# A change to a kernel

A Trainium2 kernel in raw Bass. Each change is traced through the code before it is run; then its result is given, and at the end why.

## The inputs

The reference program's inputs, by name, type and shape:

~~~text
x: float32 [8, 512, 512]
ctx_512: float32 [8, 64, 128]
L0_xattn_Wq: float32 [512, 512]
L0_xattn_Wkv_expand: float32 [1024, 128]
L0_xattn_Wout: float32 [512, 512]
L0_ffn_router_w: float32 [8, 512]
L0_ffn_wg: float32 [8, 512, 256]
L0_ffn_wu: float32 [8, 512, 256]
L0_ffn_wd: float32 [8, 256, 512]
L0_ffn_sg_w: float32 [512, 256]
L0_ffn_sg_b: float32 [256]
L0_ffn_su_w: float32 [512, 256]
L0_ffn_su_b: float32 [256]
L0_ffn_sd_w: float32 [256, 512]
L0_ffn_sd_b: float32 [512]
~~~

## The kernel

This version passes the check below. Parts that the changes do not touch are left out, as marked.

~~~python
import concourse.bass as bass
from concourse import mybir
from contextlib import ExitStack
F32 = mybir.dt.float32
F16 = mybir.dt.float16
I32 = mybir.dt.int32
U32 = mybir.dt.uint32
ALU = mybir.AluOpType
ACT = mybir.ActivationFunctionType
AX = mybir.AxisListType
P = 128
B, S, H = 8, 512, 512
NH, HD = 16, 32
SK, L = 64, 128
E, I = 8, 256
C = H // P
CI = I // P
PAIRS = NH // 2
HPC = P // HD
TPB = S // P
T = B * S // P
TOKENS = T * P
SLOTS = 2 * T + E - 1
VW = HD + 1
ROW = H + E
EPS = 1e-5
BIG = 3.4e38
FAR = 8192.0
TINY = 2.0 ** -50
SCALE = float(HD) ** -0.5
GU = C * 2 * I
WE = GU + CI * H
PIECE = 512
PIECES = WE // PIECE
W_UP = 2.0 ** 14
X_UP = 2.0 ** 11
P_UP = 2.0 ** 14
KV_UP = 2.0 ** 6
Q_DOWN = 2.0 ** -20
XW = 1.0 / (X_UP * W_UP)
M_CTX, M_WK, M_WV, M_WQ, M_WO, M_GU, M_DOWN, M_BIAS, M_R = range(9)
N_MAG = 9
MAGS = N_MAG - M_WO
(S_K, S_V, S_EXP, S_X1, S_GU, S_HID, S_BASE, S_R, S_TMP, S_TMP2) = range(10)
N_SC = 10
def xattn_moe(nc, x, ctxT, wqT, wkT, wvT, woT, routerT, experts, shared, sh_b, sd_b, out):
    xn_dram = nc.dram_tensor("normed_tokens", [TOKENS, ROW], F32, kind="Internal").ap()
    mag_dram = nc.dram_tensor("magnitudes", [E * P * 3], F32, kind="Internal").ap()
    stack = ExitStack()
    with stack:
        def sb(name, shape, dt=F32):
            return stack.enter_context(nc.sbuf_tensor(name, shape, dt))
        def sem(name):
            return stack.enter_context(nc.semaphore(name))
# ... lines 55 to 71 left out
        k_all, v_all, k_bd, v_bd = [kv_store[:, sum(sizes[:n]):sum(sizes[:n + 1])].bitcast(F16) for n in range(4)]
        k_all = k_all.rearrange("p (v c k) -> p v c k", v=2, c=C)
        v_all = v_all.rearrange("p (v b r d) -> p v b r d", v=2, b=B, r=PAIRS)
        k_bd = k_bd.rearrange("p (v c h k) -> p v c h k", v=2, c=C, h=HPC)
        v_bd = v_bd.rearrange("p (v r h w) -> p v r h w", v=2, r=PAIRS, h=2)
# ... lines 77 to 88 left out
        inv2 = sb("inv2", [P, N_MAG])
        sc = sb("sc", [P, N_SC])
        emag = sb("emag", [P, 3])
        emax = sb("emax", [P, 3])
        epow = sb("epow", [P, E, 2])
        einv = sb("einv", [P, E, 2])
        esc = sb("esc", [P, 2])
        x_in = sb("x_in", [P, 4, ROW])
        xn1 = sb("xn1", [P, H])
        xn1T = sb("xn1T", [P, 2, C, P], F16)
        qT = sb("qT", [P, 2, C, P], F16)
        probs = sb("probs", [P, NH, SK])
        probsT = sb("probsT", [P, 2, PAIRS, P], F16)
# ... lines 102 to 110 left out
        piece = sb("piece", [P, PIECE])
# ... lines 112 to 116 left out
        head_max = sb("head_max", [P, NH])
        logits = sb("logits", [P, T, E])
        TE = T * E
        def scratch(n):
            return kv_store[:, n * TE:(n + 1) * TE]
# ... lines 122 to 129 left out
        SE = SLOTS * E
# ... lines 131 to 153 left out
        psum = stack.enter_context(nc.psum_tensor("psum", [P, 8, 512], F32))
        def bank(n, k=1):
            return psum[:, n:n + k, :].rearrange("p n w -> p (n w)")
        def flat(t4):
            return t4.rearrange("p c q -> p (c q)")
# ... lines 159 to 165 left out
        k_mm, k_hi, k_split, v_mm, v_hi, v_split, k_bd_ready, v_bd_ready = [sem(n) for n in (
            "k_mm", "k_hi", "k_split", "v_mm", "v_hi", "v_split", "k_bd_ready", "v_bd_ready")]
        expert_in, e_mags, e_mags_stored, e_mags_back, e_chain, e_scales_ready, piece_hi, piece_split = [
            sem(n) for n in ("expert_in", "e_mags", "e_mags_stored", "e_mags_back", "e_chain", "e_scales_ready",
                             "piece_hi", "piece_split")]
# ... lines 171 to 175 left out
        ln_rstd = [sem("ln1_rstd"), sem("ln2_rstd")]
        xn1_ready, xn1T_mm, xn1T_hi, xn1T_ready, q_mm, qT_hi, qT_ready = [sem(n) for n in (
            "xn1_ready", "xn1T_mm", "xn1T_hi", "xn1T_ready", "q_mm", "qT_hi", "qT_ready")]
        scores_mm, masked, max_ready, shifted, probs_ready = [sem(n) for n in (
            "scores_mm", "masked", "max_ready", "shifted", "probs_ready")]
        probsT_mm, probsT_hi, probsT_ready, av_mm, recip_ready, attn_ready = [sem(n) for n in (
            "probsT_mm", "probsT_hi", "probsT_ready", "av_mm", "recip_ready", "attn_ready")]
# ... lines 183 to 201 left out
        def live(tile):
            return not isinstance(tile, int) or 0 <= tile < T
        def wait(eng, semaphore, value):
            if not isinstance(value, int) or value > 0:
                eng.wait_ge(semaphore, value)
        def plain(eng):
            eng.sem_inc(waits_met, 1)
        def over_tiles(eng, step, behind):
            for b in range(2):
                for j in range(TPB):
                    step(b, j)
            with eng.Fori(2, B) as b:
                for j in range(TPB):
                    step(b, j)
            for j in range(behind):
                step(B + j // TPB, j % TPB)
        def elive(tile):
            return not isinstance(tile, int) or 0 <= tile < SLOTS
        def over_list(eng, step, behind):
            for j in range(4):
                step(0, j)
            with eng.Fori(1, SLOTS // 4) as q:
                for j in range(4):
                    step(q, j)
            for j in range(SLOTS % 4 + behind):
                step(SLOTS // 4 + j // 4, j % 4)
        def found(e):
            return None if isinstance(e, int) and not 0 <= e < E else e
        def pieces_at(b, j):
            n = {3: 0, 0: 2, 1: 4}.get(j)
            e = found(b + (j - 3) // TPB)
            return None if n is None or e is None else (e, n)
        def raw_piece(e, k):
            return exp_raw[:, bass.ds(e * WE + k * PIECE, PIECE)]
        def split_piece(e, v, k):
            return w_exp[:, bass.ds(e, 1), v, k * PIECE:(k + 1) * PIECE].rearrange("p o w -> p (o w)")
        def value_parts(v, b, h):
            rows = slice(SK * h, SK * h + SK)
            at = (4 + b) % 8
            return v_all[rows, v, b:b + 4, :, :], psum[rows, at:at + 4, :].rearrange(
                "p b (r h d) -> p b r h d", h=2, d=HD)[:, :, :, h, :]
        block = stack.enter_context(nc.Block())
        @block.sync
        def _(sp):
            def load_x(b, j):
                tile = TPB * b + j
                wait(sp, x1_ready, tile - 3)
                sp.dma_start(x_in[:, j, 0:H], x[bass.ds(tile * P, P), :]).then_inc(x_loaded[j], 16)
            def load_expert(e):
                sp.dma_start(exp_raw[:, bass.ds(e * WE, WE)],
                             experts[:, bass.ds(e, 1), :].rearrange("p o w -> p (o w)")).then_inc(expert_in, 16)
            def through_dram(e):
                here = mag_dram[bass.ds(e * P * 3, P * 3)]
                sp.wait_ge(e_mags, 3 * (e + 1))
                sp.dma_start(here.rearrange("(p n) -> p n", n=3), emag[:, :]).then_inc(e_mags_stored, 16)
                sp.wait_ge(e_mags_stored, 16 * (e + 1))
                sp.dma_start(mag_rows[:, :], here.partition_broadcast(P)).then_inc(e_mags_back, 16)
            def step(b, j):
                tile = TPB * b + j
                t4 = tile - 4
                if live(tile + 1) and not (isinstance(b, int) and (b, j) == (0, 0)):
                    load_x(*((b, j + 1) if j < 3 else (b + 1, 0)))
                if live(t4):
                    sp.wait_ge(logits_ready, 2 * (t4 + 1))
                    sp.dma_start(xn_dram[bass.ds(t4 * P, P), :], xn2[:, j % 2, :]).then_inc(xn2_stored[j % 2], 16)
                e = found(b + 1)
                if j == 0 and isinstance(b, int) and b == 2:
                    sp.wait_ge(wsh_split, 3)
                    sp.wait_ge(wo_split, 1)
                    sp.wait_ge(wq_split, 1)
                    sp.wait_ge(k_split, 1)
                    sp.wait_ge(v_split, 4)
                if j == 0 and e is not None:
                    sp.wait_ge(expert_in, 16 * e)
                    load_expert(e)
                if live(t4):
                    sp.wait_ge(base_ready, t4 + 1)
                    sp.dma_start(out[bass.ds(t4 * P, P), :], base).then_inc(base_stored, 16)
                if j == 2 and found(b) is not None:
                    through_dram(b)
# ... lines 282 to 305 left out
        def _(pool):
# ... lines 307 to 312 left out
            pool.affine_select(out=mask[:, :], in_=mask[:, :], compare_op=ALU.is_ge, fill=-BIG, base=0,
                               pattern=[[-1, SK]], channel_multiplier=1).then_inc(const_ready, 1)
            pool.memset(ones_rows[:, :], 1.0).then_inc(const_ready, 1)
            pool.memset(bd_flat, 0.0).then_inc(kv_zeroed, 1)
            pool.wait_ge(kv_zeroed, 1)
            pool.wait_ge(const_ready, 3)
            for h in range(2):
                pool.memset(v_bd[SK * h:SK * h + SK, 0, :, h, HD:VW], 1.0).then_inc(kv_zeroed, 1)
            pool.wait_ge(kv_zeroed, 3)
            def inv_std(which, tile):
                pool.wait_ge(ln_var[which], tile + 1)
                plain(pool)
                pool.tensor_scalar(rstd[:, which, 0:1], moments[:, which, 1:2], EPS, None, ALU.add).then_inc(ln_eps[which], 1)
                pool.wait_ge(ln_eps[which], tile + 1)
                pool.tensor_tensor(rstd[:, which, 1:2], rstd[:, which, 0:1], minus_half[:, :],
                                   ALU.pow).then_inc(ln_pow[which], 1)
                pool.wait_ge(ln_pow[which], tile + 1)
                plain(pool)
                pool.tensor_scalar(rstd[:, which, 2:3], moments[:, which, 0:1], -1.0, rstd[:, which, 1:2],
                                   ALU.mult, ALU.mult).then_inc(ln_rstd[which], 1)
            def low_piece(e, k):
                pool.wait_ge(piece_hi, 2 * (e * PIECES + k + 1))
                plain(pool)
                pool.tensor_tensor(split_piece(e, 1, k), piece[:, :], split_piece(e, 0, k),
                                   ALU.subtract).then_inc(piece_split, 1)
            def step(b, j):
                tile = TPB * b + j
                t3 = tile - 3
                pieces = pieces_at(b, j)
                if live(t3):
                    inv_std(1, t3)
                if live(tile):
                    inv_std(0, tile)
                if pieces:
                    low_piece(*pieces)
                if j == 0 and live(tile):
                    wait(pool, scores_mm, tile)
                    if isinstance(b, int) and b == 0:
                        pool.wait_ge(k_split, 1)
                    if pieces:
                        pool.wait_ge(piece_split, pieces[0] * PIECES + pieces[1] + 1)
                    else:
                        pool.wait_ge(ln_rstd[0], tile + 1)
                    for h in range(HPC):
                        rows = slice(HD * h, HD * h + HD)
                        if h == 0:
                            plain(pool)
                        pool.tensor_copy(k_bd[rows, :, :, h, :], k_all[rows, :, :, bass.ds(b * SK, SK)]
                                         ).then_inc(k_bd_ready, 1)
                    pool.wait_ge(k_bd_ready, HPC * (b + 1))
                    plain(pool)
                if j == 1 and live(tile):
                    wait(pool, av_mm, tile - 1)
                    if isinstance(b, int) and b == 0:
                        pool.wait_ge(v_split, 4)
                    if pieces:
                        pool.wait_ge(piece_split, pieces[0] * PIECES + pieces[1] + 1)
                    else:
                        pool.wait_ge(ln_rstd[0], tile + 1)
                    for h in range(2):
                        rows = slice(SK * h, SK * h + SK)
                        if h == 0:
                            plain(pool)
                        pool.tensor_copy(v_bd[rows, :, :, h, 0:HD],
                                         v_all[rows, :, bass.ds(b, 1), :, :].rearrange("p v o r d -> p v (o r) d")
                                         ).then_inc(v_bd_ready, 1)
                    pool.wait_ge(v_bd_ready, 2 * (b + 1))
                    plain(pool)
                if live(t3):
                    pool.wait_ge(gu_ready, t3 + 1)
                    pool.tensor_tensor(gate_up[:, I:2 * I], gate_up[:, 0:I], gate_up[:, I:2 * I], ALU.mult).then_inc(gu_prod, 1)
                    wait(pool, base_stored, 16 * t3)
                    if isinstance(t3, int) and t3 == 0:
                        pool.wait_ge(bias_in, 32)
                    pool.tensor_tensor(base, x1, sd_bias[:, :], ALU.add).then_inc(x1b_ready, 1)
                if pieces:
                    low_piece(pieces[0], pieces[1] + 1)
                if isinstance(b, int) and (b, j) == (0, 1):
                    for n, (a, z) in enumerate(((0, GU), (GU, WE))):
                        pool.wait_ge(wsh_scaled, n + 1)
                        pool.tensor_tensor(w_sh[:, 1, a:z], sh_raw[:, a:z], w_sh[:, 0, a:z], ALU.subtract).then_inc(wsh_split, 1)
            over_tiles(pool, step, 4)
            pool.wait_ge(av_mm, T)
            pool.wait_ge(xn1T_mm, T)
            pool.wait_ge(x1_ready, T)
# ... lines 398 to 402 left out
            def iota(dst, pattern, base_value, per_partition):
                pool.iota(dst, pattern=pattern, base=base_value, channel_multiplier=per_partition,
                          allow_small_or_imprecise_dtypes=True).then_inc(route_const, 1)
# ... lines 406 to 413 left out
            def hot_lows(quad):
                if not isinstance(quad, int):
                    pool.wait_ge(hot_lo1_ready, 4 * quad)
                    plain(pool)
                pool.tensor_copy(lo_now, lo_places[:, bass.ds(4 * quad, 4)]).then_inc(lo_set, 1)
                pool.wait_ge(lo_set, quad + 1)
                for i in range(4):
                    if not isinstance(quad, int):
                        pool.wait_ge(hot_used, 8 * quad + (2 * i - 6))
                    plain(pool)
                    pool.tensor_scalar(hot_lo[:, 2 * i + 1, :], iota_p, lo_now[:, i:i + 1], None, ALU.is_equal
                                       ).then_inc(hot_lo1_ready, 1)
# ... lines 426 to 433 left out
            def gather(tile, ring):
                wait(pool, y_w_ready, tile - 3)
                plain(pool)
                pool.tensor_copy(gather_now[:, ring:ring + 1], gather_at[:, bass.ds(tile, 1)]).then_inc(gather_set, 1)
                pool.wait_ge(gather_set, tile + 1)
                plain(pool)
                pool.indirect_dma_start(x_in[:, ring, :], None, xn_dram,
                                        bass.IndirectOffsetOnAxis(gather_now[:, ring:ring + 1], 0)
                                        ).then_inc(gathered[ring], 16)
            def add(tile, ring):
                plain(pool)
                pool.tensor_copy(add_now[:, ring:ring + 1], add_at[:, bass.ds(tile, 1)]).then_inc(add_set, 1)
                pool.wait_ge(add_set, tile + 1)
                pool.wait_ge(y_ready, tile + 1)
                wait(pool, y_added, 16 * tile)
                plain(pool)
                pool.indirect_dma_start(out, bass.IndirectOffsetOnAxis(add_now[:, ring:ring + 1], 0),
                                        y[:, ring, :], None, bounds_check=TOKENS - 1, oob_is_err=False,
                                        compute_op=ALU.add).then_inc(y_added, 16)
# ... lines 453 to 466 left out
        def _(act):
            def copy(dst, src, scale, done):
                act.activation(dst, src, ACT.Copy, scale=scale).then_inc(done, 1)
            def first_weights():
                act.wait_ge(scales_ready, 1)
                act.wait_ge(k_mm, 1)
                copy(k_all[:, 0, :, :].rearrange("p c k -> p (c k)"), bank(0, 4), sc[:, S_K:S_K + 1], k_hi)
                copy(w_q[:, 0, :], wq_raw, sc[:, S_TMP:S_TMP + 1], wq_hi)
                for b in (0, 4):
                    act.wait_ge(v_mm, b + 4)
                    for h in range(2):
                        copy(*value_parts(0, b, h), sc[SK * h:SK * h + SK, S_V:S_V + 1], v_hi)
            def more_weights():
                act.wait_ge(wo_in, 16)
                act.wait_ge(wsh_in, 32)
                act.wait_ge(scales_ready, 2)
                copy(w_o[:, 0, :], wo_raw, inv2[:, M_WO:M_WO + 1], wo_hi)
                copy(w_sh[:, 0, 0:GU], sh_raw[:, 0:GU], inv2[:, M_GU:M_GU + 1], wsh_hi)
                copy(w_sh[:, 0, GU:WE], sh_raw[:, GU:WE], inv2[:, M_DOWN:M_DOWN + 1], wsh_hi)
                copy(w_r[:, 0, :], r_raw, inv2[:, M_R:M_R + 1], wsh_hi)
                for n, (a, z, m) in enumerate(((0, GU, M_GU), (GU, WE, M_DOWN))):
                    act.wait_ge(wsh_hi, n + 1)
                    copy(sh_raw[:, a:z], sh_raw[:, a:z], inv2[:, m:m + 1], wsh_scaled)
            def high_piece(e, k):
                which = 0 if k < GU // PIECE else 1
                act.wait_ge(e_scales_ready, e + 1)
                wait(act, piece_split, e * PIECES + k)
                plain(act)
                copy(split_piece(e, 0, k), raw_piece(e, k), esc[:, which:which + 1], piece_hi)
                copy(piece[:, :], raw_piece(e, k), esc[:, which:which + 1], piece_hi)
            def step(b, j):
                tile = TPB * b + j
                t1, t2, t3, t4 = [tile - n for n in range(1, 5)]
                pieces = pieces_at(b, j)
                if live(t4):
                    act.wait_ge(hidT_mm, t4 + 1)
                    copy(flat(hidT[:, 0, :, :]), psum[:, 4, 0:I], sc[:, S_HID:S_HID + 1], hidT_hi)
                    copy(logits[:, bass.ds(t4, 1), :], psum[:, 4, I:I + E], sc[:, S_R:S_R + 1], logits_ready)
                    copy(xn2[:, j % 2, H:ROW], psum[:, 4, I:I + E], sc[:, S_R:S_R + 1], logits_ready)
                if live(t2):
                    act.wait_ge(probsT_mm, t2 + 1)
                    for n in range(2):
                        copy(probsT[:, 0, 4 * n:4 * n + 4, :], bank(n), P_UP, probsT_hi)
                if live(t3):
                    act.wait_ge(ln_rstd[1], t3 + 1)
                    wait(act, xn2_stored[(j + 1) % 2], 16 * (TPB // 2 * b + (j - 3) // 2))
                    act.activation(xn2[:, (j + 1) % 2, 0:H], x1, ACT.Identity, bias=rstd[:, 1, 2:3],
                                   scale=rstd[:, 1, 1:2]).then_inc(xn2_ready, 1)
                if live(t1):
                    act.wait_ge(q_mm, t1 + 1)
                    copy(flat(qT[:, 0, :, :]), bank(5), Q_DOWN, qT_hi)
                if pieces:
                    high_piece(*pieces)
                if live(t3):
                    act.wait_ge(xn2T_mm, t3 + 1)
                    copy(flat(xn2T[:, 0, :, :]), bank(6), X_UP, xn2T_hi)
                if live(tile):
                    act.wait_ge(ln_rstd[0], tile + 1)
                    act.activation(xn1[:, :], x_in[:, j, 0:H], ACT.Identity, bias=rstd[:, 0, 2:3],
                                   scale=rstd[:, 0, 1:2]).then_inc(xn1_ready, 1)
                if live(t2):
                    act.wait_ge(attnT_mm, t2 + 1)
                    copy(flat(attnT[:, 0, :, :]), bank(4), 1.0, attnT_hi)
                if pieces:
                    high_piece(pieces[0], pieces[1] + 1)
                if live(t1):
                    act.wait_ge(shifted, t1 + 1)
                    act.activation(probs[:, :, :], probs[:, :, :], ACT.Exp, scale=sc[:, S_EXP:S_EXP + 1]).then_inc(probs_ready, 1)
                if live(tile):
                    act.wait_ge(xn1T_mm, tile + 1)
                    copy(flat(xn1T[:, 0, :, :]), bank(7), X_UP, xn1T_hi)
                if live(t3):
                    act.wait_ge(gu_ready, t3 + 1)
                    act.activation(hid[:, :], gate_up[:, 0:I], ACT.Tanh, scale=0.5).then_inc(tanh_ready, 1)
                if isinstance(b, int) and (b, j) == (0, 0):
                    first_weights()
                if isinstance(b, int) and (b, j) == (0, 1):
                    more_weights()
            over_tiles(act, step, 4)
            def estep(q, j):
                t = 4 * q + j
                if elive(t - 2):
                    act.wait_ge(ehidT_mm, t - 1)
# ... lines 550 to 561 left out
        def _(dve):
            links = [0]
            def link(ins):
                links[0] += 1
                ins.then_inc(scale_chain, 1)
                dve.wait_ge(scale_chain, links[0])
            def magnitude(col, src):
                dve.tensor_reduce(mags[:, col:col + 1], src, AX.X, ALU.max, apply_absolute_value=True).then_inc(mags_ready, 1)
            def powers(a, z, group):
                n = z - a
                dve.wait_ge(mags_turned, group)
                link(dve.tensor_reduce(mag_max[0:n, group - 1:group], psum[0:n, 6, 0:P], AX.X, ALU.max))
                dve.tensor_scalar(mag_diag[0:n, group - 1, 0:n], ident[0:n, 0:n], mag_max[0:n, group - 1:group], None,
                                  ALU.mult).then_inc(diag_ready, 1)
                dve.wait_ge(mags_spread, group)
                link(dve.tensor_scalar(maxima[:, a:z], psum[:, 6, P:P + n], TINY, None, ALU.max))
                link(dve.tensor_scalar(pow2[:, a:z].bitcast(I32), maxima[:, a:z].bitcast(I32), 0x7F800000, None,
                                       ALU.bitwise_and))
                link(dve.tensor_scalar(inv2[:, a:z].bitcast(I32), pow2[:, a:z].bitcast(I32), -1.0, float(0x7F000000),
                                       ALU.mult, ALU.add))
            def col(table, n):
                return table[:, n:n + 1]
            def low(dst, src, scale, high, done):
                dve.scalar_tensor_tensor(dst, src, scale, high, ALU.mult, ALU.subtract).then_inc(done, 1)
            def first_weights():
                dve.wait_ge(ctx_in, 64)
                magnitude(M_CTX, staged[0])
                magnitude(M_WK, wk_sb)
                magnitude(M_WV, wv_sb)
                dve.wait_ge(wq_in, 16)
                magnitude(M_WQ, wq_raw)
                powers(0, M_WO, 1)
                link(dve.tensor_scalar(col(sc, S_TMP), col(inv2, M_WQ), W_UP, None, ALU.mult))
                link(dve.tensor_scalar(col(sc, S_K), col(inv2, M_WK), col(inv2, M_CTX), KV_UP, ALU.mult, ALU.mult))
                link(dve.tensor_scalar(col(sc, S_V), col(inv2, M_WV), col(inv2, M_CTX), KV_UP, ALU.mult, ALU.mult))
                link(dve.tensor_scalar(col(sc, S_EXP), col(pow2, M_WK), col(pow2, M_CTX), SCALE * XW / (Q_DOWN * KV_UP),
                                       ALU.mult, ALU.mult))
                dve.tensor_scalar(col(sc, S_EXP), col(sc, S_EXP), col(pow2, M_WQ), None, ALU.mult).then_inc(scales_ready, 1)
                dve.wait_ge(k_hi, 1)
                low(k_all[:, 1, :, :].rearrange("p c k -> p (c k)"), bank(0, 4), col(sc, S_K),
                    k_all[:, 0, :, :].rearrange("p c k -> p (c k)"), k_split)
                for n, b in enumerate((0, 4)):
                    for h in range(2):
                        dve.wait_ge(v_hi, 2 * n + h + 1)
                        dst, src = value_parts(1, b, h)
                        low(dst, src, sc[SK * h:SK * h + SK, S_V:S_V + 1], value_parts(0, b, h)[0], v_split)
                    if n == 0:
                        dve.wait_ge(wq_hi, 1)
                        low(w_q[:, 1, :], wq_raw, col(sc, S_TMP), w_q[:, 0, :], wq_split)
                dve.wait_ge(wo_in, 16)
                magnitude(M_WO, wo_raw)
                dve.wait_ge(wsh_in, 32)
                magnitude(M_GU, sh_raw[:, 0:GU])
                magnitude(M_DOWN, sh_raw[:, GU:WE])
                dve.wait_ge(bias_in, 32)
                magnitude(M_BIAS, sh_bias[:, :])
                magnitude(M_R, r_raw)
            def more_scales():
                powers(M_WO, N_MAG, 2)
                link(dve.tensor_scalar(col(sc, S_X1), col(pow2, M_WV), col(pow2, M_CTX), 1.0 / (KV_UP * W_UP),
                                       ALU.mult, ALU.mult))
                link(dve.tensor_scalar(col(sc, S_X1), col(sc, S_X1), col(pow2, M_WO), None, ALU.mult))
                link(dve.tensor_scalar(col(sc, S_GU), col(pow2, M_GU), XW, None, ALU.mult))
                link(dve.tensor_scalar(col(sc, S_R), col(pow2, M_R), XW, None, ALU.mult))
                link(dve.tensor_scalar(col(sc, S_TMP2), col(pow2, M_BIAS), 2.0, None, ALU.mult))
                link(dve.scalar_tensor_tensor(col(sc, S_TMP2), col(pow2, M_GU), 2.0 ** 10, col(sc, S_TMP2),
                                              ALU.mult, ALU.add))
                g, inv_g = col(sc, S_BASE), col(sc, S_HID)
                link(dve.tensor_scalar(g.bitcast(I32), col(sc, S_TMP2).bitcast(I32), 0x7F800000, None, ALU.bitwise_and))
                link(dve.tensor_scalar(inv_g.bitcast(I32), g.bitcast(I32), -1.0, float(0x7F000000), ALU.mult, ALU.add))
                link(dve.tensor_scalar(inv_g, inv_g, inv_g, 2.0 ** 12, ALU.mult, ALU.mult))
                link(dve.tensor_scalar(g, g, g, 2.0 ** -13 / W_UP, ALU.mult, ALU.mult))
                link(dve.tensor_scalar(g, g, col(pow2, M_DOWN), None, ALU.mult))
                dve.tensor_scalar(inv2[:, M_WO:N_MAG], inv2[:, M_WO:N_MAG], W_UP, None, ALU.mult).then_inc(scales_ready, 1)
            def more_weights():
                dve.wait_ge(scales_ready, 2)
                dve.wait_ge(wo_hi, 1)
                low(w_o[:, 1, :], wo_raw, col(inv2, M_WO), w_o[:, 0, :], wo_split)
                dve.wait_ge(wsh_hi, 3)
                low(w_r[:, 1, :], r_raw, col(inv2, M_R), w_r[:, 0, :], wsh_split)
            def stage_stats(which, src, tile):
                dve.bn_stats(stats[:, which, :], src).then_inc(ln_chain[which], 1)
                dve.wait_ge(ln_chain[which], tile + 1)
                plain(dve)
                dve.bn_aggr(moments[:, which, :], stats[:, which, :]).then_inc(ln_var[which], 1)
            def expert_magnitudes(e, part):
                if part == 0:
                    dve.wait_ge(expert_in, 16 * (e + 1))
                    wait(dve, e_mags_stored, 16 * e)
                    spans = ((0, 0, GU // 2), (1, GU // 2, GU // 2))
                else:
                    spans = ((2, GU, WE - GU),)
                for n, start, size in spans:
                    plain(dve)
                    dve.tensor_reduce(emag[:, n:n + 1], exp_raw[:, bass.ds(e * WE + start, size)], AX.X, ALU.max,
                                      apply_absolute_value=True).then_inc(e_mags, 1)
            def expert_scales(e):
                steps = [0]
                def then(ins):
                    steps[0] += 1
                    ins.then_inc(e_chain, 1)
                    dve.wait_ge(e_chain, 5 * e + steps[0])
                dve.wait_ge(e_mags_back, 16 * (e + 1))
                wait(dve, piece_split, PIECES * e)
                plain(dve)
                then(dve.tensor_reduce(emax[:, :], mag_rows[:, 0:3 * P].rearrange("p (q n) -> p n q", q=P), AX.X, ALU.max))
                then(dve.tensor_scalar(emax[:, 1:3], emax[:, 1:3], TINY, None, ALU.max))
                then(dve.tensor_tensor(emax[:, 1:2], emax[:, 0:1], emax[:, 1:2], ALU.max))
                p2 = epow[:, bass.ds(e, 1), :].rearrange("p o n -> p (o n)")
                i2 = einv[:, bass.ds(e, 1), :].rearrange("p o n -> p (o n)")
                then(dve.tensor_scalar(p2.bitcast(I32), emax[:, 1:3].bitcast(I32), 0x7F800000, None, ALU.bitwise_and))
                then(dve.tensor_scalar(i2.bitcast(I32), p2.bitcast(I32), -1.0, float(0x7F000000), ALU.mult, ALU.add))
                dve.tensor_scalar(esc[:, :], i2, W_UP, None, ALU.mult).then_inc(e_scales_ready, 1)
            def step(b, j):
                tile = TPB * b + j
                t1, t2, t3, t4 = [tile - n for n in range(1, 5)]
                e = found(b)
                if live(t3):
                    dve.wait_ge(proj_mm, t3 + 1)
# ... lines 681 to 692 left out
                        dve.wait_ge(probsT_hi, 2 * t2 + n + 1)
                        low(probsT[:, 1, 4 * n:4 * n + 4, :].rearrange("p r q -> p (r q)"), bank(n), P_UP,
                            probsT[:, 0, 4 * n:4 * n + 4, :].rearrange("p r q -> p (r q)"), probsT_ready)
                if live(tile):
                    dve.wait_ge(x_loaded[j], 16 * (b + 1))
                    stage_stats(0, x_in[:, j, 0:H], tile)
                if e is not None and j == 3:
                    expert_scales(e)
                if live(t1):
                    dve.wait_ge(qT_hi, t1 + 1)
                    low(flat(qT[:, 1, :, :]), bank(5), Q_DOWN, flat(qT[:, 0, :, :]), qT_ready)
                if live(t2):
                    dve.wait_ge(av_mm, t2 + 1)
                    av = psum[:, 0:2, 0:4 * 2 * VW].rearrange("p n (q w) -> p n q w", w=VW)
                    dve.reciprocal(recip[:, :].rearrange("p (n q) -> p n q", n=2), av[:, :, :, HD]).then_inc(recip_ready, 1)
                    dve.wait_ge(recip_ready, t2 + 1)
                    wait(dve, attnT_mm, t2)
                    dve.tensor_tensor(attn[:, :, :].rearrange("p (n q) d -> p n q d", n=2), av[:, :, :, 0:HD],
                                      recip[:, :].rearrange("p (n q) -> p n q", n=2)[:, :, :, None].to_broadcast(
                                          [P, 2, NH // 2, HD]), ALU.mult).then_inc(attn_ready, 1)
                if live(t4):
                    dve.wait_ge(down_mm, t4 + 1)
# ... lines 715 to 719 left out
                if live(t1):
                    dve.wait_ge(scores_mm, t1 + 1)
                    wait(dve, probsT_mm, t1)
                    scores = bank(2, 2).rearrange("p (h k) -> p h k", k=SK)
                    if j == 1:
                        dve.tensor_tensor(probs[:, :, :], scores, mask[:, None, :].to_broadcast([P, NH, SK]),
                                          ALU.min).then_inc(masked, 1)
                        dve.wait_ge(masked, b + 1)
                        scores = probs[:, :, :]
                    dve.tensor_reduce(head_max[:, :], scores, AX.X, ALU.max).then_inc(max_ready, 1)
                    dve.wait_ge(max_ready, t1 + 1)
                    dve.tensor_tensor(probs[:, :, :], scores, head_max[:, :, None].to_broadcast([P, NH, SK]),
                                      ALU.subtract).then_inc(shifted, 1)
                if live(t2):
                    dve.wait_ge(attnT_hi, t2 + 1)
                    dve.tensor_tensor(flat(attnT[:, 1, :, :]), bank(4), flat(attnT[:, 0, :, :]),
                                      ALU.subtract).then_inc(attnT_ready, 1)
                if live(t3):
                    dve.wait_ge(gu_mm, t3 + 1)
                    dve.scalar_tensor_tensor(gate_up[:, :], bank(6), col(sc, S_GU), sh_bias[:, :], ALU.mult,
                                             ALU.add).then_inc(gu_ready, 1)
                if live(tile):
                    dve.wait_ge(xn1T_hi, tile + 1)
                    low(flat(xn1T[:, 1, :, :]), bank(7), X_UP, flat(xn1T[:, 0, :, :]), xn1T_ready)
                if live(t3):
                    dve.wait_ge(tanh_ready, t3 + 1)
                    dve.wait_ge(gu_prod, t3 + 1)
                    dve.scalar_tensor_tensor(hid[:, :], hid[:, :], 1.0, gate_up[:, I:2 * I],
                                             ALU.add, ALU.mult).then_inc(hid_ready, 1)
                if e is not None and j in (1, 2):
                    expert_magnitudes(e, j - 1)
                if isinstance(b, int) and (b, j) == (0, 0):
                    first_weights()
                    more_scales()
                if isinstance(b, int) and (b, j) == (0, 1):
                    more_weights()
            dve.wait_ge(const_ready, 2)
            over_tiles(dve, step, 4)
            links[0] = 0
            def link(ins):
                links[0] += 1
                ins.then_inc(route_chain, 1)
                dve.wait_ge(route_chain, links[0])
            def by_te(a):
                return a.rearrange("p (t e) -> p t e", **te)
            def by_et(a):
                return a.rearrange("p (e t) -> p e t", **te)
            def over_e(a):
                return a[:, :, None].to_broadcast([P, T, E])
# ... lines 769 to 773 left out
            def pick(values, oneh):
                link(dve.tensor_reduce(best, values, AX.X, ALU.max))
                link(dve.tensor_tensor(by_te(eq), values, over_e(best), ALU.is_equal))
                link(dve.tensor_tensor(eq, eq, rev, ALU.mult))
                link(dve.tensor_reduce(top, by_te(eq), AX.X, ALU.max))
                link(dve.tensor_tensor(by_te(oneh), by_te(eq), over_e(top), ALU.is_equal))
# ... lines 780 to 809 left out
            def hot_high(t, k, n):
                at_t = bass.ds(t, 1)
                dve.tensor_scalar(hot_hi[:, n, :], iota_s, hi[:, k, at_t], token_no[:, at_t], ALU.is_equal,
                                  ALU.mult).then_inc(hot_hi_ready, 1)
                if k == 0:
                    dve.tensor_scalar(hot_lo[:, n, :], iota_p, lo[:, k, at_t], None, ALU.is_equal).then_inc(hot_lo0_ready, 1)
# ... lines 816 to 826 left out
            def over_slots(a):
                return a[:, None, :].to_broadcast([P, SLOTS, E])
# ... lines 829 to 856 left out
            def estep(q, j):
# ... lines 858 to 863 left out
                if elive(t - 2):
                    dve.wait_ge(ehidT_hi, t - 1)
                    dve.tensor_tensor(flat(hidT[:, 1, :, :]), psum[:, 2, 0:I], flat(hidT[:, 0, :, :]),
                                      ALU.subtract).then_inc(ehidT_ready, 1)
                if elive(t - 1):
                    wait(dve, y_w_ready, t - 1)
# ... lines 870 to 886 left out
        def _(pe):
            def transposes(dst, src, n, done):
                for c in range(n):
                    last = pe.transpose(dst[:, c * P:(c + 1) * P], src[:, c * P:(c + 1) * P], ident[:, :])
                last.then_inc(done, 1)
            PASSES = ((0, 0), (0, 1), (1, 0))
            def product(dst, lhsT, rhs, n, done=None):
                for c in range(n):
                    for a, z in PASSES:
                        last = pe.matmul(dst, lhsT(a, c), rhs(z, c), start=(c == 0 and a == z == 0),
                                         stop=(c == n - 1 and a == 1))
                if done is not None:
                    last.then_inc(done, 1)
            def chunks(t4):
                return lambda v, c: t4[:, v, c, :]
            def columns(w, width, first=0):
                return lambda v, c: w[:, v, first + c * width:first + (c + 1) * width]
            def spread_magnitudes(a, z):
                n = z - a
                pe.wait_ge(mags_ready, z)
                pe.transpose(psum[0:n, 6, 0:P], mags[:, a:z], ident[:, :]).then_inc(mags_turned, 1)
                pe.wait_ge(diag_ready, 1 if a == 0 else 2)
                pe.matmul(psum[:, 6, P:P + n], ones_rows[0:n, :], mag_diag[0:n, 0 if a == 0 else 1, 0:n],
                          start=True, stop=True).then_inc(mags_spread, 1)
            def values(b):
                pe.matmul(bank((4 + b) % 8), ctx_sb[:, b, :, :].rearrange("p d k -> p (d k)"), wv_sb,
                          start=True, stop=True).then_inc(v_mm, 1)
            def first_products():
# ... lines 915 to 922 left out
                for b in range(4):
                    values(b)
                pe.wait_ge(k_split, 1)
                for b in range(4, B):
                    values(b)
                pe.wait_ge(v_split, 2)
            pe.wait_ge(const_ready, 3)
            def step(b, j):
# ... lines 931 to 936 left out
                if live(t1):
                    pe.wait_ge(xn1T_ready, t1 + 1)
                    wait(pe, x1_ready, t3 + 1 if live(t3) else 0)
                    if isinstance(t1, int) and t1 == 0:
                        pe.wait_ge(wq_split, 1)
# ... lines 942 to 950 left out
                if live(t2):
                    pe.wait_ge(probsT_ready, 2 * (t2 + 1))
                    if j == 2:
                        pe.wait_ge(v_bd_ready, 2 * (b + 1))
                    for r in range(PAIRS):
                        dst = psum[:, r // 4, (r % 4) * 2 * VW:(r % 4 + 1) * 2 * VW]
                        for a, z in PASSES:
                            last = pe.matmul(dst, probsT[:, a, r, :], v_bd[:, z, r, :, :].rearrange("p h w -> p (h w)"),
                                             start=(a == z == 0), stop=(a == 1))
                    last.then_inc(av_mm, 1)
                if live(t4):
                    pe.wait_ge(hidT_ready, t4 + 1)
# ... lines 963 to 1013 left out
            def place(t, k, n, half, first, last):
                pe.wait_ge(hot_hi_ready, 2 * t + k + 1)
                pe.wait_ge((hot_lo0_ready, hot_lo1_ready)[k], t + 1)
                pe.matmul(psum[:, 1 + half, 0:SLOTS], hot_lo[:, n, :], hot_hi[:, n, :], start=first,
                          stop=last).then_inc(hot_used, 1)
            pe.wait_ge(places_ready, 1)
            for half in range(2):
                def quad_of(quad, first=False, last=False):
                    for i in range(4):
                        for k in range(2):
                            place(4 * quad + i, k, 2 * i + k, half, first and i + k == 0, last and i + k == 4)
# ... lines 1025 to 1029 left out
            def expert_weights(e, width, first=0):
                return lambda v, c: w_exp[:, bass.ds(e, 1), v, first + c * width:first + (c + 1) * width].rearrange(
                    "p o w -> p (o w)")
# ... lines 1033 to 1055 left out
def kernel(**inputs):
# ... lines 1057 to 1060 left out
    def rows(w):
        return w.reshape(-1, P, w.shape[-1]).transpose(1, 0, 2)
    def ffn(wg, wu, wd):
        gu = np.concatenate([rows(wg), rows(wu)], axis=2)
        return np.concatenate([gu.reshape(P, -1), rows(wd).reshape(P, -1)], axis=1)
# ... lines 1066 to 1082 left out
    args = [nc.dram_tensor(n, v.shape, mybir.dt.from_np(v.dtype), kind="ExternalInput").ap() for n, v in arrays.items()]
    out = nc.dram_tensor("out", [TOKENS, H], F32, kind="ExternalOutput").ap()
# ... lines 1085 to 1088 left out
~~~

## The check

Each version is built for the chip and then run in the instruction-level simulator with its race detector on. The run must end, and the outputs must be finite and agree with the reference within bounds. A version can fail by a data race, a semaphore race, a deadlock, NaN or inf, wrong values, a read of memory that it has not written, or a refusal by the build. The simulator fills memory that was never written with NaN and refuses most reads of bytes that still belong to an earlier tile.

## Change 1, to the kernel above

~~~diff
--- before.py
+++ after.py
@@ -92,7 +92,7 @@
         emax = sb("emax", [P, 3])
         epow = sb("epow", [P, E, 2])
         einv = sb("einv", [P, E, 2])
-        esc = sb("esc", [P, 2])
+        esc = sb("esc", [P, E, 2])
         x_in = sb("x_in", [P, 4, ROW])
         xn1 = sb("xn1", [P, H])
         xn1T = sb("xn1T", [P, 2, C, P], F16)
@@ -228,9 +228,8 @@
         def found(e):
             return None if isinstance(e, int) and not 0 <= e < E else e
         def pieces_at(b, j):
-            n = {3: 0, 0: 2, 1: 4}.get(j)
-            e = found(b + (j - 3) // TPB)
-            return None if n is None or e is None else (e, n)
+            e = found(b - 1)
+            return (None, ()) if e is None else (e, ((0,), (1, 2), (3,), (4, 5))[j])
         def raw_piece(e, k):
             return exp_raw[:, bass.ds(e * WE + k * PIECE, PIECE)]
         def split_piece(e, v, k):
@@ -338,46 +337,13 @@
             def step(b, j):
                 tile = TPB * b + j
                 t3 = tile - 3
-                pieces = pieces_at(b, j)
+                e, pieces = pieces_at(b, j)
                 if live(t3):
                     inv_std(1, t3)
                 if live(tile):
                     inv_std(0, tile)
                 if pieces:
-                    low_piece(*pieces)
-                if j == 0 and live(tile):
-                    wait(pool, scores_mm, tile)
-                    if isinstance(b, int) and b == 0:
-                        pool.wait_ge(k_split, 1)
-                    if pieces:
-                        pool.wait_ge(piece_split, pieces[0] * PIECES + pieces[1] + 1)
-                    else:
-                        pool.wait_ge(ln_rstd[0], tile + 1)
-                    for h in range(HPC):
-                        rows = slice(HD * h, HD * h + HD)
-                        if h == 0:
-                            plain(pool)
-                        pool.tensor_copy(k_bd[rows, :, :, h, :], k_all[rows, :, :, bass.ds(b * SK, SK)]
-                                         ).then_inc(k_bd_ready, 1)
-                    pool.wait_ge(k_bd_ready, HPC * (b + 1))
-                    plain(pool)
-                if j == 1 and live(tile):
-                    wait(pool, av_mm, tile - 1)
-                    if isinstance(b, int) and b == 0:
-                        pool.wait_ge(v_split, 4)
-                    if pieces:
-                        pool.wait_ge(piece_split, pieces[0] * PIECES + pieces[1] + 1)
-                    else:
-                        pool.wait_ge(ln_rstd[0], tile + 1)
-                    for h in range(2):
-                        rows = slice(SK * h, SK * h + SK)
-                        if h == 0:
-                            plain(pool)
-                        pool.tensor_copy(v_bd[rows, :, :, h, 0:HD],
-                                         v_all[rows, :, bass.ds(b, 1), :, :].rearrange("p v o r d -> p v (o r) d")
-                                         ).then_inc(v_bd_ready, 1)
-                    pool.wait_ge(v_bd_ready, 2 * (b + 1))
-                    plain(pool)
+                    low_piece(e, pieces[0])
                 if live(t3):
                     pool.wait_ge(gu_ready, t3 + 1)
                     pool.tensor_tensor(gate_up[:, I:2 * I], gate_up[:, 0:I], gate_up[:, I:2 * I], ALU.mult).then_inc(gu_prod, 1)
@@ -385,8 +351,8 @@
                     if isinstance(t3, int) and t3 == 0:
                         pool.wait_ge(bias_in, 32)
                     pool.tensor_tensor(base, x1, sd_bias[:, :], ALU.add).then_inc(x1b_ready, 1)
-                if pieces:
-                    low_piece(pieces[0], pieces[1] + 1)
+                if len(pieces) > 1:
+                    low_piece(e, pieces[1])
                 if isinstance(b, int) and (b, j) == (0, 1):
                     for n, (a, z) in enumerate(((0, GU), (GU, WE))):
                         pool.wait_ge(wsh_scaled, n + 1)
@@ -489,15 +455,16 @@
                     copy(sh_raw[:, a:z], sh_raw[:, a:z], inv2[:, m:m + 1], wsh_scaled)
             def high_piece(e, k):
                 which = 0 if k < GU // PIECE else 1
+                esc_now = esc[:, bass.ds(e, 1), which]
                 act.wait_ge(e_scales_ready, e + 1)
                 wait(act, piece_split, e * PIECES + k)
                 plain(act)
-                copy(split_piece(e, 0, k), raw_piece(e, k), esc[:, which:which + 1], piece_hi)
-                copy(piece[:, :], raw_piece(e, k), esc[:, which:which + 1], piece_hi)
+                copy(split_piece(e, 0, k), raw_piece(e, k), esc_now, piece_hi)
+                copy(piece[:, :], raw_piece(e, k), esc_now, piece_hi)
             def step(b, j):
                 tile = TPB * b + j
                 t1, t2, t3, t4 = [tile - n for n in range(1, 5)]
-                pieces = pieces_at(b, j)
+                e, pieces = pieces_at(b, j)
                 if live(t4):
                     act.wait_ge(hidT_mm, t4 + 1)
                     copy(flat(hidT[:, 0, :, :]), psum[:, 4, 0:I], sc[:, S_HID:S_HID + 1], hidT_hi)
@@ -516,10 +483,19 @@
                     act.wait_ge(q_mm, t1 + 1)
                     copy(flat(qT[:, 0, :, :]), bank(5), Q_DOWN, qT_hi)
                 if pieces:
-                    high_piece(*pieces)
+                    high_piece(e, pieces[0])
                 if live(t3):
                     act.wait_ge(xn2T_mm, t3 + 1)
                     copy(flat(xn2T[:, 0, :, :]), bank(6), X_UP, xn2T_hi)
+                if j == 1 and live(tile):
+                    wait(act, av_mm, tile - 1)
+                    if isinstance(b, int) and b == 0:
+                        act.wait_ge(v_split, 4)
+                    for h in range(2):
+                        rows = slice(SK * h, SK * h + SK)
+                        plain(act)
+                        copy(v_bd[rows, :, :, h, 0:HD],
+                             v_all[rows, :, bass.ds(b, 1), :, :].rearrange("p v o r d -> p v (o r) d"), 1.0, v_bd_ready)
                 if live(tile):
                     act.wait_ge(ln_rstd[0], tile + 1)
                     act.activation(xn1[:, :], x_in[:, j, 0:H], ACT.Identity, bias=rstd[:, 0, 2:3],
@@ -527,8 +503,17 @@
                 if live(t2):
                     act.wait_ge(attnT_mm, t2 + 1)
                     copy(flat(attnT[:, 0, :, :]), bank(4), 1.0, attnT_hi)
-                if pieces:
-                    high_piece(pieces[0], pieces[1] + 1)
+                if j == 0 and live(tile):
+                    wait(act, scores_mm, tile)
+                    if isinstance(b, int) and b == 0:
+                        first_weights()
+                        act.wait_ge(k_split, 1)
+                    for h in range(HPC):
+                        rows = slice(HD * h, HD * h + HD)
+                        plain(act)
+                        copy(k_bd[rows, :, :, h, :], k_all[rows, :, :, bass.ds(b * SK, SK)], 1.0, k_bd_ready)
+                if len(pieces) > 1:
+                    high_piece(e, pieces[1])
                 if live(t1):
                     act.wait_ge(shifted, t1 + 1)
                     act.activation(probs[:, :, :], probs[:, :, :], ACT.Exp, scale=sc[:, S_EXP:S_EXP + 1]).then_inc(probs_ready, 1)
@@ -538,8 +523,6 @@
                 if live(t3):
                     act.wait_ge(gu_ready, t3 + 1)
                     act.activation(hid[:, :], gate_up[:, 0:I], ACT.Tanh, scale=0.5).then_inc(tanh_ready, 1)
-                if isinstance(b, int) and (b, j) == (0, 0):
-                    first_weights()
                 if isinstance(b, int) and (b, j) == (0, 1):
                     more_weights()
             over_tiles(act, step, 4)
@@ -662,7 +645,6 @@
                     ins.then_inc(e_chain, 1)
                     dve.wait_ge(e_chain, 5 * e + steps[0])
                 dve.wait_ge(e_mags_back, 16 * (e + 1))
-                wait(dve, piece_split, PIECES * e)
                 plain(dve)
                 then(dve.tensor_reduce(emax[:, :], mag_rows[:, 0:3 * P].rearrange("p (q n) -> p n q", q=P), AX.X, ALU.max))
                 then(dve.tensor_scalar(emax[:, 1:3], emax[:, 1:3], TINY, None, ALU.max))
@@ -671,7 +653,8 @@
                 i2 = einv[:, bass.ds(e, 1), :].rearrange("p o n -> p (o n)")
                 then(dve.tensor_scalar(p2.bitcast(I32), emax[:, 1:3].bitcast(I32), 0x7F800000, None, ALU.bitwise_and))
                 then(dve.tensor_scalar(i2.bitcast(I32), p2.bitcast(I32), -1.0, float(0x7F000000), ALU.mult, ALU.add))
-                dve.tensor_scalar(esc[:, :], i2, W_UP, None, ALU.mult).then_inc(e_scales_ready, 1)
+                dve.tensor_scalar(esc[:, bass.ds(e, 1), :].rearrange("p o n -> p (o n)"), i2, W_UP, None, ALU.mult
+                                  ).then_inc(e_scales_ready, 1)
             def step(b, j):
                 tile = TPB * b + j
                 t1, t2, t3, t4 = [tile - n for n in range(1, 5)]
@@ -696,8 +679,6 @@
                 if live(tile):
                     dve.wait_ge(x_loaded[j], 16 * (b + 1))
                     stage_stats(0, x_in[:, j, 0:H], tile)
-                if e is not None and j == 3:
-                    expert_scales(e)
                 if live(t1):
                     dve.wait_ge(qT_hi, t1 + 1)
                     low(flat(qT[:, 1, :, :]), bank(5), Q_DOWN, flat(qT[:, 0, :, :]), qT_ready)
@@ -727,13 +708,14 @@
                         dve.wait_ge(masked, b + 1)
                         scores = probs[:, :, :]
                     dve.tensor_reduce(head_max[:, :], scores, AX.X, ALU.max).then_inc(max_ready, 1)
-                    dve.wait_ge(max_ready, t1 + 1)
-                    dve.tensor_tensor(probs[:, :, :], scores, head_max[:, :, None].to_broadcast([P, NH, SK]),
-                                      ALU.subtract).then_inc(shifted, 1)
                 if live(t2):
                     dve.wait_ge(attnT_hi, t2 + 1)
                     dve.tensor_tensor(flat(attnT[:, 1, :, :]), bank(4), flat(attnT[:, 0, :, :]),
                                       ALU.subtract).then_inc(attnT_ready, 1)
+                if live(t1):
+                    dve.wait_ge(max_ready, t1 + 1)
+                    dve.tensor_tensor(probs[:, :, :], scores, head_max[:, :, None].to_broadcast([P, NH, SK]),
+                                      ALU.subtract).then_inc(shifted, 1)
                 if live(t3):
                     dve.wait_ge(gu_mm, t3 + 1)
                     dve.scalar_tensor_tensor(gate_up[:, :], bank(6), col(sc, S_GU), sh_bias[:, :], ALU.mult,
@@ -746,8 +728,10 @@
                     dve.wait_ge(gu_prod, t3 + 1)
                     dve.scalar_tensor_tensor(hid[:, :], hid[:, :], 1.0, gate_up[:, I:2 * I],
                                              ALU.add, ALU.mult).then_inc(hid_ready, 1)
-                if e is not None and j in (1, 2):
-                    expert_magnitudes(e, j - 1)
+                if e is not None and j in (0, 2):
+                    expert_magnitudes(e, j // 2)
+                if e is not None and j == 3:
+                    expert_scales(e)
                 if isinstance(b, int) and (b, j) == (0, 0):
                     first_weights()
                     more_scales()
~~~

### Trace

1. The hunks in order.
 - `esc` becomes [P, E, 2] float32: 64 bytes per partition instead of 8.
 - `pieces_at` now gives expert b-1, with pieces (0), (1,2), (3), (4,5) for j = 0..3.
 - Pool loses both block-diagonal copies (`k_bd`, `v_bd`) with their waits on scores_mm, av_mm, k_split, v_split and piece_split. It keeps `low_piece`.
 - ACT `high_piece` reads `esc[:, bass.ds(e, 1), which]`.
 - ACT gains the `v_bd` copies (j == 1, before the xn1 activation) and the `k_bd` copies (j == 0, after the attnT copy).
 - ACT's `first_weights()` moves from the end of step (0,0) to just before the first `k_bd` copies.
 - DVE `expert_scales` drops its piece_split wait, writes `esc` per expert and moves to the end of j == 3.
 - DVE's subtraction of head_max moves behind the attnT subtraction.
 - `expert_magnitudes` runs at j = 0 and 2 instead of 1 and 2.

2. `esc`. GU = 4·512 = 2048, WE = 2048 + 2·512 = 3072, PIECES = 6. The new scalar operand has shape [P, 1], legal as an ACT scale. Growth is 56 bytes per partition. The writer's `esc[:, bass.ds(e, 1), :]` and the reader's slice name the same words, and `act.wait_ge(e_scales_ready, e + 1)` orders the read behind the write. Expert e+1 writes other words, so the removed wait no longer guards `esc`. Only DVE is seen to use `emax`, `epow` and `einv` here, chained by `then`. Closed.

3. Piece counts. At b = 0, `found(-1)` is None, so there are no pieces. At b = 1 expert 0 gets 1, 2, 1, 2 pieces, six in all; at b = 5 expert 4 does; at b = 8, the four trailing steps of `over_tiles(..., 4)`, expert 7 does. Both engines go through k = 0..5. ACT waits for piece_split at 6e + k, and Pool waits for piece_hi at 2(6e + k + 1). Each ACT piece makes two increments and each Pool piece one, so the counts agree. In the two-piece steps, ACT's second `high_piece` needs Pool's first `low_piece` of the same step. Pool issues that one first, after its `inv_std` calls and before its gu_ready wait. Closed.

4. Does ACT write `k_bd` while Pool may still be zeroing it? Pool waits for `kv_zeroed` at 3 before any step. ACT's first `k_bd` copy comes after `act.wait_ge(ln_rstd[0], tile + 1)`, and that increment comes from Pool's `inv_std(0, 0)`, issued after Pool's wait on the zeroing. The order is carried through that semaphore. The ones in the HD column are likewise behind it, and the `v_bd` copies come a step later on ACT. Closed.

5. Operands of the moved copies. `k_bd` rows start at partitions 0, 32, 64 and 96; `v_bd` rows at 0 and 64. Each copy stays on its own partitions, SBUF to SBUF in float16 with scale 1.0, so the values are preserved. The increments stay 4 per batch on `k_bd_ready` and 2 on `v_bd_ready`, matching PE's `v_bd_ready` wait of 2(b + 1).

6. Where does `first_weights()` now fall on ACT? At (0,0), tile = 0 and t1..t4 are negative, so those blocks are skipped. ACT's program in that step is:
 - `act.wait_ge(ln_rstd[0], 1)` and the xn1 activation;
 - `wait(act, scores_mm, 0)`, which emits nothing;
 - `first_weights()`, beginning with `act.wait_ge(scales_ready, 1)`;
 - `act.wait_ge(k_split, 1)` and four `k_bd` copies;
 - only then `act.wait_ge(xn1T_mm, 1)` and `copy(flat(xn1T[:, 0, :, :]), bank(7), X_UP, xn1T_hi)`.
 In the old order the xn1T copy came before `first_weights()`.

7. Who raises scales_ready to 1? The printed increments are DVE's last instruction in the S_EXP group of its `first_weights`, and the last one of `more_scales`. Both are called under `if isinstance(b, int) and (b, j) == (0, 0)` at the end of DVE's step, which the diff leaves in place.

8. What does DVE do before that call at (0,0)? It runs `stage_stats(0, x_in[:, 0, 0:H], 0)`, then under `if live(tile)` comes `dve.wait_ge(xn1T_hi, tile + 1)`, that is xn1T_hi ≥ 1, followed by the low part of xn1T. Next is `expert_magnitudes(0, 0)`, then `first_weights()`. So DVE cannot reach the scales until xn1T_hi is 1.

9. The cycle. ACT stands at scales_ready ≥ 1, with its xn1T_hi increment later in its own program. DVE stands at xn1T_hi ≥ 1, with its scales_ready increment later in its own program. Could ACT run the xn1T copy ahead? The Trainium skill's page on the tensor engine states that ACT and DVE queues are strict FIFO, so neither instruction passes the wait. Could the first two steps take another path? `over_tiles` starts with integer b = 0, j = 0 on both engines, so both blocks are emitted in full.

10. Can hidden lines break the cycle? DVE's hidden lines 681-692 lie between a `live(t3)` wait and the probsT work of t2, and 715-719 follow a `live(t4)` wait. No printed line moves `first_weights` there, and the call is printed at the end. The copy with xn1T_hi is printed once, on ACT. The increment does not depend on data or timing, so no schedule avoids the block.

11. The other DVE moves. At j = 0, `expert_magnitudes(0, 0)` needs expert_in at 16; the load of expert 0 lies in left-out lines. Part 1 at j = 2 completes e_mags to 3(e + 1), as `through_dram` at j = 2 needs. `expert_scales` at the end of j = 3 waits for e_mags_back from that step of SP. ACT's first need is e_scales_ready ≥ e + 1 at j = 0 of batch e + 1, after DVE's j = 3 of batch e. Consistent.

12. The moved subtraction. `scores` is set in the earlier t1 block and reused under the same condition. At j = 1 it names `probs`; otherwise it names banks 2 and 3. In between, DVE's attnT subtraction waits for attnT_hi, which ACT raises before its own wait on `shifted`. No cycle appears there.

13. The `v_bd` wait at tile 5 is `av_mm` ≥ 4, met by PE's av products of tile 3 in PE step 5. ACT now holds the xn1 activation of tile 5 behind it. Whether PE places the xn1 transposes of tile 5 ahead of those products is in left-out lines, so this stays open; it would only be met later than step 9.

14. Weighing. The `esc` indexing, the piece counts, the zeroing order and the DVE reordering hold by the quoted lines. The circular wait in the first step, ACT on scales_ready and DVE on xn1T_hi, is certain on every schedule and comes before any output. The forecast is a deadlock at step (0,0).

Verdict before the run: it deadlocks (chance of passing: 3 in 100).

### Result

The version deadlocked.

~~~text
DeadlockException: Deadlock detected!
simulate(): machine quiescent with 12 timeline(s) still parked — deadlock:
  Core 0: ACT waits for DVE, DVE waits for ACT.
  The program has branches, so an instruction said to be still to come may never run.
  Core 0: ACT is stuck at I-1191 (EventSemaphore, just before kernel.py:435): scales_ready (Sem114) is 0 and must be >= 1. DVE I-1978 (TensorScalarPtr, kernel.py:582) would add 1, but comes 18 instructions after I-1947, where DVE is stuck; 1 more instruction would add to it.
  Core 0: DVE is stuck at I-1947 (TensorScalarPtr, kernel.py:568): xn1T_hi (Sem154) is 0 and must be >= 1. ACT I-1210 (Activation, kernel.py:435) would add 1, but comes 15 instructions after I-1191, where ACT is stuck; 11 more instructions would add to it.
  Core 0: SP is stuck at I-70 (DMACopy, kernel.py:255): e_mags (Sem131) is 0 and must be >= 3. DVE I-1950 (TensorReduce, kernel.py:639) would add 1, but comes 2 instructions after I-1947, where DVE is stuck; 8 more instructions would add to it.
  Core 0: PE is stuck at I-3281 (Matmult, kernel.py:891): mags_ready (Sem109) is 0 and must be >= 4. DVE I-1954 (TensorReduce, kernel.py:552) would add 1, but comes 5 instructions after I-1947, where DVE is stuck; 8 more instructions would add to it.
  Core 0: PL is stuck at I-361 (EventSemaphore, just before kernel.py:324): ln1_var (Sem144) is 1 a
~~~

## Trying a fix

Step 9 found this cycle. The message's ACT wait, scales_ready 0 against 1 at I-1191, and DVE wait, xn1T_hi 0 against 1 at I-1947, are its two sides. The SP and PE waits need later DVE instructions. ACT must raise xn1T_hi before first_weights().

~~~diff
--- before.py
+++ after.py
@@ -504,4 +504,12 @@
                     act.wait_ge(attnT_mm, t2 + 1)
                     copy(flat(attnT[:, 0, :, :]), bank(4), 1.0, attnT_hi)
+                if len(pieces) > 1:
+                    high_piece(e, pieces[1])
+                if live(t1):
+                    act.wait_ge(shifted, t1 + 1)
+                    act.activation(probs[:, :, :], probs[:, :, :], ACT.Exp, scale=sc[:, S_EXP:S_EXP + 1]).then_inc(probs_ready, 1)
+                if live(tile):
+                    act.wait_ge(xn1T_mm, tile + 1)
+                    copy(flat(xn1T[:, 0, :, :]), bank(7), X_UP, xn1T_hi)
                 if j == 0 and live(tile):
                     wait(act, scores_mm, tile)
@@ -513,12 +521,4 @@
                         plain(act)
                         copy(k_bd[rows, :, :, h, :], k_all[rows, :, :, bass.ds(b * SK, SK)], 1.0, k_bd_ready)
-                if len(pieces) > 1:
-                    high_piece(e, pieces[1])
-                if live(t1):
-                    act.wait_ge(shifted, t1 + 1)
-                    act.activation(probs[:, :, :], probs[:, :, :], ACT.Exp, scale=sc[:, S_EXP:S_EXP + 1]).then_inc(probs_ready, 1)
-                if live(tile):
-                    act.wait_ge(xn1T_mm, tile + 1)
-                    copy(flat(xn1T[:, 0, :, :]), bank(7), X_UP, xn1T_hi)
                 if live(t3):
                     act.wait_ge(gu_ready, t3 + 1)
~~~

ACT now raises xn1T_hi before it waits for scales_ready, so DVE can reach first_weights(). The k_bd copies stay on ACT, in step j == 0, with four increments per batch and the same waits; no space is added. The main risk is a second deadlock hidden so far: the v_bd copies wait for av_mm before the xn1 activation, and PE's order there is in left-out lines. That order is likely safe, so a pass is favoured. Chance of passing: 77 in 100.

The patched version passed the check.

The run confirms that raising xn1T_hi first ends the deadlock (not run on a chip). The patch cures the fault. It gives up the early place of the `k_bd` copies in batches 1 to 7, which now follow the Exp activation and its wait on `shifted`. By the printed order, moving only batch 0's block behind the xn1T copy should also break the cycle. The forecast guessed PE's order from left-out lines; the pass bears it out.

## Why change 1 failed

A wait can be met only if the increments it needs do not themselves depend on that wait being passed, whether by program order or through waits on other engines. The waits and increments are in the code; the in-order queues of ACT and DVE are stated by the Trainium skill's tensor engine page. Before the change, the xn1T copy stood ahead of ACT's `first_weights()`, which ended the step. The skill's hang page names unsatisfiable waits as a cause, so a chip would hang too (not run).

The trace in hindsight. The verdict before the run was right. Steps 6 to 9 decided it and hold. Recounted: six pieces per expert, waits of 6e + k and 2(6e + k + 1), and `av_mm` ≥ 4 at tile 5 met by tile 3's products in step 5. Step 11 left expert 0's load open, but SP had reached `through_dram(0)`, so it had passed its expert_in ≥ 16 wait of step (0, 0). Step 13 left PE's order open; the patched version keeps the `v_bd` copies in that place and passes, so that wait closes no cycle.

To carry over. When a block that holds a wait moves earlier in an engine's program, list the increments that engine makes after the new place, and check that the engine it waits for does not need one of them, directly or through a third engine, before signalling.
